# A change to a kernel

A Trainium2 kernel in raw Bass. Each change is traced through the code before it is run; then its result is given, and at the end why.

## The inputs

From the reference program:

~~~python
kernel_name = 'mk_recurrent_d1_jaxref_r8_2ecb94'
~~~

The reference program's inputs, by name, type and shape:

~~~text
L0_attn_hidden_states: float32 [8, 512, 256]
L0_attn_q_a_w: float32 [192, 256]
L0_attn_q_a_ln_w: float32 [192]
L0_attn_q_b_w: float32 [3072, 192]
L0_attn_kv_a_w: float32 [128, 256]
L0_attn_kv_a_ln_w: float32 [64]
L0_attn_kv_b_w: float32 [4096, 64]
L0_attn_o_w: float32 [256, 2048]
L0_ffn_w1: float32 [8, 256, 1024]
L0_ffn_b1: float32 [8, 1024]
L0_ffn_w2: float32 [8, 1024, 256]
L0_ffn_b2: float32 [8, 256]
~~~

## The kernel

This version passes the check below. Parts that the changes do not touch are left out, as marked.

~~~python
from contextlib import ExitStack
import numpy as np
import concourse.bass as bass
from concourse import mybir
FP32 = mybir.dt.float32
FP32R = mybir.dt.float32r
FP16 = mybir.dt.float16
ALU = mybir.AluOpType
ACT = mybir.ActivationFunctionType
P = 128
BATCH, SEQ, DIM = 8, 512, 256
TOKENS = BATCH * SEQ
HEADS, NOPE, ROPE, VDIM = 16, 128, 64, 128
QK = NOPE + ROPE
Q_LORA, KV_LORA = 192, 64
EXPERTS, FF = 8, 1024
CAP = SEQ // EXPERTS
# ... lines 18 to 20 left out
TILES = SEQ // P
KD = DIM // P
GROUPS = 4
GH = HEADS // GROUPS
HW = KV_LORA + ROPE
GW = GH * HW
LATENT = Q_LORA + KV_LORA + ROPE
# ... lines 28 to 40 stand in the diff
NEG = -3.0e38
def fp(ap):
    return ap.bitcast(FP32)
def build(nc, x, q_a_w, q_a_ln, q_b_w, kv_a_w, kv_a_ln, kv_b_w, o_w, w1, b1, w2, b2, cos_t, sin_t, out):
    z_dram = nc.dram_tensor("z_scratch", [TOKENS, DIM], FP32, kind="Internal").ap()
    xt_dram = nc.dram_tensor("xt_scratch", [P, 2, KD, TOKENS], FP32, kind="Internal").ap()
    ctx = ExitStack()
    with ctx:
        def sb(name, shape, dt=FP32, where=ctx):
            return where.enter_context(nc.sbuf_tensor(name, shape, dt))
# ... lines 51 to 57 stand in the diff
            wq_h=sb("wq_h", [P, 2, HEADS * HW], FP32R),
            wq_l=sb("wq_l", [P, 2, HEADS * HW], FP32R),
            wo_h=sb("wo_h", [P, HEADS // 2, DIM], FP32R),
            wo_l=sb("wo_l", [P, HEADS // 2, DIM], FP32R),
            b1t=sb("b1t", [P, EXPERTS * FT]),
        )
        with ExitStack() as two:
            xt_h = two.enter_context(nc.sbuf_tensor("xt_h", [P, KD, TOKENS], FP32R))
            xt_l = two.enter_context(nc.sbuf_tensor("xt_l", [P, KD, TOKENS], FP32R))
# ... lines 67 to 73 stand in the diff
            )
            with ExitStack() as own:
# ... lines 76 to 82 stand in the diff
            w2, b2):
    assert BATCH == PAIRS
    def sb(name, shape, dt=FP32):
# ... lines 86 to 92 stand in the diff
    mean_var = sb("mean_var", [P, TILES, 2])
    rstd = sb("rstd", [P, TILES])
    wa_in = sb("wa_in", [P, 3, DIM])
    b1_in = sb("b1_in", [EXPERTS * FT, P])
# ... lines 97 to 110 left out
    s_const = sem("constants_made")
# ... lines 112 to 135 left out
    def steps(engine, step, between=None):
# ... lines 137 to 145 left out
    with nc.Block() as block:
        @block.sync
        def _(sp):
            def step(b, odd, last):
# ... lines 150 to 157 left out
                sp.dma_start(wo_in[:, odd], o_rows[:, :, bass.ds(b * 2 * VDIM, 2 * VDIM)]).then_inc(s_w[odd], 16)
            steps(sp, step)
# ... lines 160 to 177 stand in the diff
                pool.tensor_scalar(rstd[:], mean_var[:, :, 1], LN_EPS, None, ALU.add).then_inc(s_eps, 1)
                pool.wait_ge(s_eps, b + 1)
                pool.tensor_tensor(rstd[:], rstd[:], minus_half[:, 0:TILES], ALU.pow).then_inc(s_rstd, 1)
# ... lines 181 to 183 left out
                pool.tensor_tensor(w, w, kv_ln[:, :].unsqueeze(1).to_broadcast([P, 4, KV_LORA]),
                                   ALU.mult).then_inc(s_gain, 1)
            steps(pool, step)
        @block.scalar
        def _(act):
# ... lines 189 to 200 left out
            for dst, src in small:
                act.dma_start(dst, src).then_inc(s_small, 16)
            act.wait_ge(s_small, 16 * SMALL)
            def step(b, odd, last):
# ... lines 205 to 209 left out
                for k in range(KD):
                    act.wait_ge(s_tr, KD * b + k + 1)
                    act.copy(xt_h[:, k, bass.ds(b * SEQ, SEQ)], norm_bank[odd][k][:, :]).then_inc(s_hi, 1)
# ... lines 213 to 215 left out
            def down():
                for k in range(KD):
                    act.wait_ge(s_job, k + 1)
                    act.copy(keep["wa_h"][:, k, :], down_bank(k)[:, 0:LATENT]).then_inc(s_job_hi, 1)
            steps(act, step, down)
        @block.vector
        def _(dve):
# ... lines 223 to 235 left out
            def step(b, odd, last):
# ... lines 237 to 254 left out
                for k in range(KD):
                    dve.wait_ge(s_hi, KD * b + k + 1)
                    dve.tensor_tensor(xt_l[:, k, bass.ds(b * SEQ, SEQ)], norm_bank[odd][k][:, :],
                                      fp(xt_h[:, k, bass.ds(b * SEQ, SEQ)]), ALU.subtract).then_inc(s_lo, 1)
# ... lines 259 to 262 left out
            def down():
# ... lines 264 to 267 left out
                dve.wait_ge(s_job, KD + 1)
                dve.tensor_copy(keep["b1t"][:, :], down_bank(KD)[:, 0:EXPERTS * FT]).then_inc(s_job_free, 1)
# ... lines 270 to 273 left out
        def _(pe):
            def step(b, odd, last):
# ... lines 276 to 278 left out
                if last:
                    pe.wait_ge(s_job_free, KD + 1)
# ... lines 281 to 296 left out
                for k in range(KD):
                    pe.wait_ge(s_lo, KD * b + k + 1)
# ... lines 299 to 308 left out
            def down():
                pe.wait_ge(s_small, 16 * SMALL)
                pe.wait_ge(s_query_free, 2 + BATCH - 2)
                for k in range(KD):
                    if k == 1:
                        pe.wait_ge(s_wot, 1 + BATCH - 1)
                    for i, rows in enumerate((P, P, ROPE)):
                        ins = pe.transpose(down_bank(k)[:, i * P:i * P + rows], wa_in[0:rows, i, k * P:(k + 1) * P],
                                           ident[0:rows, 0:rows])
                    ins.then_inc(s_job, 1)
# ... lines 319 to 332 stand in the diff
    act_h = sb("act_h", [P, 4, CAP * BATCH], FP32R)
    act_l = sb("act_l", [P, 4, CAP * BATCH], FP32R)
    z = sb("z", [P, TILES, DIM])
    up = bank[0:4]
# ... lines 337 to 342 stand in the diff
    s_w1s = sem("w1_split")
    s_w2s = sem("w2_split")
# ... lines 345 to 349 left out
    s_z = sem("z_ready")
# ... lines 351 to 354 left out
    with nc.Block() as block:
        @block.sync
        def _(sp):
            sp.wait_ge(s_w1, 16)
            sp.dma_start(w1_in[:, 1], w1_rows[:, 1]).then_inc(s_w1, 16)
            sp.wait_ge(s_w2s, FT)
            sp.dma_start(w2_in[:, :, :], w2_rows[:, 1]).then_inc(s_w2, 16)
            sp.sem_inc(s_zst, 32)
            def load(e):
                sp.wait_ge(s_w1, 16 * (e + 2))
                sp.wait_ge(s_w1s, FT * (e + 1))
                sp.dma_start(w1_in[:, bass.ds(e % 2, 1)].rearrange("p o k f -> p (o k) f"),
                             w1_rows[:, bass.ds((e + 2) % EXPERTS, 1)].rearrange("p e k f -> p (e k) f")) \
                    .then_inc(s_w1, 16)
# ... lines 369 to 390 stand in the diff
            return w1_in[:, bass.ds(e % 2, 1), :, k * P:(k + 1) * P]
        @block.scalar
        def _(act):
            def split_w1(e, k):
                act.wait_ge(s_w1, 16 * (e + 1))
                act.copy(w1_tile(w1_h, k).unsqueeze(1), w1_loaded(e, k)).then_inc(s_w1h, 1)
            def split_w2(loads, k):
                act.wait_ge(s_w2, 16 * loads)
                act.copy(w2_h[:, k, :], w2_in[:, k, :]).then_inc(s_w2h, 1)
# ... lines 400 to 404 left out
            with act.Fori(0, EXPERTS) as e:
                for k in range(FT + LAG + 1):
                    if k < FT:
                        act.wait_ge(s_up, FT * e + k + 1)
                        act.wait_ge(s_act, FT * e + k + 1)
                        act.activation(gelu[:, k % 2, :], up[k % 4][:, :], ACT.Gelu,
                                       bias=keep["b1t"][:, bass.ds(e * FT + k, 1)]).then_inc(s_gelu, 1)
# ... lines 412 to 416 left out
        def _(dve):
# ... lines 418 to 421 left out
            def split_w2(done, k):
                dve.wait_ge(s_w2h, done + k + 1)
# ... lines 424 to 426 left out
            dve.sem_inc(s_z, TILES)
            for k in range(FT):
# ... lines 429 to 435 stand in the diff
                        dve.wait_ge(s_gelu, 4 + FT * e + k + 1)
                        dve.wait_ge(s_down, FT * e + k + 1)
                        dve.tensor_copy(act_h[:, k % 4, :], gelu[:, k % 2, :]).then_inc(s_act_h, 1)
                        dve.wait_ge(s_act_h, FT * e + k + 1)
                        dve.tensor_tensor(act_l[:, k % 4, :], gelu[:, k % 2, :], fp(act_h[:, k % 4, :]),
                                          ALU.subtract).then_inc(s_act, 1)
                        split_w1(e + 1, k)
                    if k > LAG:
# ... lines 444 to 452 stand in the diff
            x_h = xt_h[:, :, :].rearrange("p k (b s) -> p k b s", s=SEQ)
            x_l = xt_l[:, :, :].rearrange("p k (b s) -> p k b s", s=SEQ)
            with pe.Fori(0, EXPERTS) as e:
                for k in range(FT + LAG):
                    if k < FT:
                        pe.wait_ge(s_w1s, FT * e + k + 1)
                        pe.wait_ge(s_gelu, FT * e + k + 1)
                        ps = up[k % 4][:, :].rearrange("p (b c) -> p b c", c=CAP)
# ... lines 461 to 467 left out
                    if k >= LAG:
# ... lines 469 to 471 left out
                        if j == 0:
                            pe.wait_ge(s_z, TILES * (e + 1))
# ... lines 474 to 481 left out
def attend(nc, own, bank, keep, xt_dram, z_dram, x, cos_t, sin_t, out):
    def sb(name, shape, dt=FP32):
# ... lines 484 to 492 stand in the diff
    q_lat = sb("q_lat", [P, 2, 2 * P])
    keys = sb("keys", [P, 2, HW])
    turn = sb("turn", [P, 2, 2, ROPE])
    qlt_h = sb("qlt_h", [P, 2, SEQ], FP32R)
# ... lines 497 to 500 left out
    q_tok = sb("q_tok", [P, TILES, GH, HW])
    q_turn = sb("q_turn", [P, 2, GH, ROPE])
# ... lines 503 to 515 left out
    x_res = sb("x_res", [P, TILES, DIM])
    gate = sb("gate", [P, TILES, DIM])
    tanh = sb("tanh", [P, TILES, DIM])
    result = sb("result", [P, TILES, DIM])
# ... lines 520 to 526 stand in the diff
    s_stored = sem("result_stored")
    s_projected = sem("output_projected")
# ... lines 529 to 539 left out
    s_work = sem("work_bank_ready")
    s_work_hi = sem("work_bank_copied_by_scalar")
    s_work_free = sem("work_bank_free")
# ... lines 543 to 547 left out
    s_qturn = sem("query_rotation_products_ready")
    s_qtok = sem("queries_turned")
    s_passed = sem("waits_passed")
    NEXT = [("latent", 0), ("latent", 1), ("flip", 0), ("latent", 2), ("flip", 1), ("latent", 3), ("flip", 2),
            ("flip", 3)] + [("query", (0, t)) for t in range(TILES)] + [("queryT", (0, j)) for j in range(GH)]
    plan = {step: ("mixedT", j) for j, step in enumerate(MIXED_TURN_STEPS)}
    for g in range(1, GROUPS):
        for steps, kind in ((QUERY_STEPS[g - 1], "query"), (QUERY_TURN_STEPS[g - 1], "queryT")):
            for i, step in enumerate(steps):
                assert step not in plan
                plan[step] = (kind, (g, i))
# ... lines 559 to 607 stand in the diff
            def latent(job, done, t):
                pool.wait_ge(s_work_hi, job + 1)
                pool.sem_inc(s_passed, 1)
                pool.tensor_scalar(rms[:, t % 2, :], mean_sq[:, t % 2, :], RMS_EPS, None, ALU.add).then_inc(s_eps, 1)
# ... lines 612 to 655 stand in the diff
                                   scale=float(Q_LORA) ** -0.5, accum_out=mean_sq[:, at % 2, 0:1])
                    ins = act.activation(q_lat[:, at % 2, Q_LORA:], ps[:, Q_LORA:Q_LORA + KV_LORA], ACT.Square,
                                         scale=float(KV_LORA) ** -0.5, accum_out=mean_sq[:, at % 2, 1:2])
                elif kind == "flip":
                    cols = slice(at * P, (at + 1) * P)
                    act.copy(qlt_h[:, :, cols], ps[:, 0:2 * P].rearrange("p (a c) -> p a c", a=2))
                    ins = act.copy(keyt_h[:, bass.ds(par, 1), cols], ps[:, 2 * P:3 * P].unsqueeze(1))
                elif kind == "query":
                    g, t = at
                    ins = act.copy(q_tok[:, t, :, :], ps[:, :].rearrange("p (h f) -> p h f", h=GH))
                elif kind == "queryT":
                    g, j = at
                    ins = act.copy(qt_h[:, g % 2, j, :], ps[:, :])
                else:
                    ins = act.copy(mt_h[:, at, :], ps[:, :])
# ... lines 671 to 678 stand in the diff
                        act.wait_ge(s_turned, 4 + UNITS * b + u + 1)
                        act.wait_ge(s_mix, UNITS * b + u + 1)
# ... lines 681 to 684 left out
                    if s < UNITS:
                        act.wait_ge(s_scores_free, 2 + UNITS * b + s + 1)
                        act.wait_ge(s_turned, UNITS * b + s + 1)
                        act.activation(probs[:, s % 4, 0:keys_of(s)], scores[:, s % 2, 0:keys_of(s)], ACT.Exp,
                                       scale=-1.0, bias=neg_max[:, s % 2:s % 2 + 1],
                                       accum_out=sums[:, s // TILES % 2, s % TILES:s % TILES + 1]) \
# ... lines 691 to 706 stand in the diff
                    dve.wait_ge(s_split, lat_done + t + 1)
                    dve.tensor_scalar(q_lat[:, t % 2, 0:Q_LORA], raw[:, t % 2, 0:Q_LORA], rms[:, t % 2, 0:1], None, ALU.mult)
                    dve.tensor_scalar(q_lat[:, t % 2, Q_LORA:], raw[:, t % 2, P:Q_LORA], rms[:, t % 2, 0:1], None, ALU.mult)
                    dve.tensor_scalar(keys[:, t % 2, 0:KV_LORA], raw[:, t % 2, Q_LORA:Q_LORA + KV_LORA],
                                      rms[:, t % 2, 1:2], None, ALU.mult)
                    src = raw[:, t % 2, Q_LORA + KV_LORA:]
                    dve.tensor_tensor(turn[:, t % 2, 0, :], src, cos[:, t, :], ALU.mult)
                    dve.tensor_tensor(turn[:, t % 2, 1, :].rearrange("p (a f) -> p a f", a=2),
                                      src.rearrange("p (a f) -> p a f", a=2)[:, ::-1, :],
                                      sin[:, t, :].rearrange("p (a f) -> p a f", a=2),
                                      ALU.mult).then_inc(s_turn, 1)
                    dve.wait_ge(s_turn, lat_done + t + 1)
                    dve.tensor_tensor(keys[:, t % 2, KV_LORA:], turn[:, t % 2, 0, :], turn[:, t % 2, 1, :],
                                      ALU.add).then_inc(s_keys, 1)
                    row = bass.ds(par * TILES + t, 1)
                    src = keys[:, t % 2, 0:KV_LORA].unsqueeze(1)
                    dve.tensor_scalar(lat[:, row, 0, :], src, C_SCALE, None, ALU.mult).then_inc(s_split, 1)
                    dve.wait_ge(s_split, 1 + lat_done + t + 1)
                    dve.scalar_tensor_tensor(lat[:, row, 1, :], src, C_SCALE, lat[:, row, 0, :], ALU.mult,
                                             ALU.subtract)
                    return
                dve.wait_ge(s_work_hi, index + 1)
                if kind == "flip":
                    cols = slice(at * P, (at + 1) * P)
                    dve.tensor_tensor(qlt_l[:, cols], ps[:, 0:P], fp(qlt_h[:, 0, cols]), ALU.subtract)
                    dve.tensor_tensor(qlt_h[64:P, 1, cols], ps[64:P, P:2 * P], fp(qlt_h[64:P, 1, cols]),
                                      ALU.subtract)
                    ins = dve.tensor_tensor(keyt_l[:, bass.ds(par, 1), cols], ps[:, 2 * P:3 * P].unsqueeze(1),
                                            fp(keyt_h[:, bass.ds(par, 1), cols]), ALU.subtract)
                elif kind == "queryT":
                    g, j = at
                    ins = dve.tensor_tensor(qt_l[:, g % 2, j, :], ps[:, :], fp(qt_h[:, g % 2, j, :]), ALU.subtract)
                else:
                    ins = dve.tensor_tensor(mt_l[:, at, :], ps[:, :], fp(mt_h[:, at, :]), ALU.subtract)
                ins.then_inc(s_work_free, 1)
            dve.wait_ge(s_rope, 32)
            for free, count in ((s_scores_free, 2), (s_pt, 2), (s_mix_free, 2), (s_result, TILES),
# ... lines 744 to 756 stand in the diff
                        dve.wait_ge(s_mix, 4 + UNITS * b + TILES * (h + 1))
                        dve.wait_ge(s_inv, HEADS * b + h + 1)
                        dve.wait_ge(s_mixed, HEADS * b + h + 1)
                        dve.tensor_tensor(mixed2[:, h % 2], mix_bank[h % 2][:, :]
                                          .rearrange("p (t a c) -> p t a c", a=2, c=KV_LORA),
                                          inv_sums[:, h % 2, :].unsqueeze(2).unsqueeze(3)
                                          .to_broadcast([P, TILES, 2, KV_LORA]), ALU.mult).then_inc(s_mix_free, 1)
                    if s < UNITS:
                        N = keys_of(s)
# ... lines 766 to 786 left out
                        dve.wait_ge(s_probs, 2 + UNITS * b + TILES * (h + 1))
                        dve.reciprocal(inv_sums[:, h % 2, :], sums[:, h % 2, :]).then_inc(s_inv, 1)
# ... lines 789 to 796 stand in the diff
                    dve.tensor_tensor(result[:, t, :], out_bank[t][:, 0:DIM], gate[:, t, :],
                                      ALU.mult).then_inc(s_projected_free, 1)
# ... lines 799 to 804 stand in the diff
                n = 0
                for (a_h, a_l), (w_h, w_l) in parts:
                    for a, w in ((a_h, w_h), (a_h, w_l), (a_l, w_h)):
# ... lines 808 to 817 stand in the diff
                    cols = slice(at * P, (at + 1) * P)
                    ins = three(ps[:, 0:LATENT],
                                [((xs[:, 0, k, cols], xs[:, 1, k, cols]), (keep["wa_h"][:, k, :], keep["wa_l"][:, k, :]))
                                 for k in range(KD)])
                elif kind == "flip":
                    pe.wait_ge(s_keys, lat_done * TILES + at + 1)
                    pe.transpose(ps[:, 0:P], q_lat[:, at % 2, 0:P], ident[:, :])
                    pe.transpose(ps[:, P:2 * P], q_lat[:, at % 2, P:], ident[:, :])
                    ins = pe.transpose(ps[:, 2 * P:3 * P], keys[:, at % 2, :], ident[:, :])
                elif kind == "query":
                    g, t = at
                    rows, cols = slice(t * P, (t + 1) * P), slice(g * GW, (g + 1) * GW)
                    wq_h, wq_l = keep["wq_h"], keep["wq_l"]
                    pairs = ((qlt_h[:, 0, rows], wq_h[:, 0, cols]), (qlt_h[:, 0, rows], wq_l[:, 0, cols]),
                             (qlt_l[:, rows], wq_h[:, 0, cols]),
                             (qlt_h[:, 1, rows], wq_h[:, 1, cols]), (qlt_h[:, 1, rows], wq_l[:, 1, cols]))
                    for i, (a, w) in enumerate(pairs):
                        ins = pe.matmul(ps[:, :], a, w, start=(i == 0), stop=(i == len(pairs) - 1))
                elif kind == "queryT":
                    g, j = at
                    if j == 0:
                        pe.wait_ge(s_qtok, 1 + q_done + TILES)
                    for t in range(TILES):
                        ins = pe.transpose(ps[:, t * P:(t + 1) * P], q_tok[:, t, j, :], ident[:, :])
                else:
                    pe.wait_ge(s_mixed, mixed_done + 2 * at + 2)
                    for t in range(TILES):
                        ins = pe.transpose(ps[:, t * P:(t + 1) * P], mixed[:, at % 2, t, :], ident[:, :])
                ins.then_inc(s_work, 1)
            pe.sem_inc(s_turned, 4)
# ... lines 848 to 861 stand in the diff
                    for j in pairs:
                        rows = slice(t * P, (t + 1) * P)
                        for i, (a, w) in enumerate(((mt_h, "wo_h"), (mt_h, "wo_l"), (mt_l, "wo_h"))):
# ... lines 865 to 867 left out
                for s in range(STEPS):
                    if s < UNITS:
# ... lines 870 to 876 stand in the diff
                        N = max(keys_of(s), 2 * P)
                        rows = slice(t * P, (t + 1) * P)
                        par = bass.ds(b % 2, 1)
                        ps = score_bank[s % 2][:, 0:N].unsqueeze(1)
                        three(ps, [((qt_h[:, g % 2, j, rows], qt_l[:, g % 2, j, rows]),
                                          (keyt_h[:, par, 0:N], keyt_l[:, par, 0:N]))]).then_inc(s_scores, 1)
# ... lines 883 to 893 left out
                    if 0 <= u < UNITS:
                        h, t = u // TILES, u % TILES
                        pe.wait_ge(s_pt, 2 + UNITS * b + u + 1)
                        if t == 0:
                            pe.wait_ge(s_mix_free, HEADS * b + h + 1)
                        for k in range(t + 1):
                            for i, pt in enumerate((pt_h, pt_l)):
                                ins = pe.matmul(mix_bank[h % 2][:, t * P:(t + 1) * P].unsqueeze(1), pt[:, u % 4, k, :],
                                                lat[:, bass.ds(b % 2 * TILES + k, 1), :, :]
                                                .rearrange("p o a c -> p o (a c)"),
                                                start=(k == 0 and i == 0), stop=(k == t and i == 1))
# ... lines 905 to 925 stand in the diff
    f32 = np.float32
    inv_freq = f32(1.0) / f32(ROPE_THETA) ** (np.arange(0, ROPE, 2, dtype=f32) / f32(ROPE))
    angle = np.outer(np.arange(SEQ, dtype=f32), inv_freq.astype(f32)).astype(f32)
    cos, sin = np.cos(angle), np.sin(angle)
# ... lines 930 to 943 left out
~~~

## The check

Each version is built for the chip and then run in the instruction-level simulator with its race detector on. The run must end, and the outputs must be finite and agree with the reference within bounds. A version can fail by a data race, a semaphore race, a deadlock, NaN or inf, wrong values, a read of memory that it has not written, or a refusal by the build. The simulator fills memory that was never written with NaN and refuses most reads of bytes that still belong to an earlier tile.

## Change 1, to the kernel above

~~~diff
--- before.py
+++ after.py
@@ -28,13 +28,13 @@
 PAIRS = HEADS // 2
 UNITS = HEADS * TILES
 FT = FF // P
-QUERY_STEPS = ((0, 2, 4, 6), (17, 19, 21, 23), (35, 37, 39, 41))
-QUERY_TURN_STEPS = ((10, 12, 14, 16), (26, 30, 32, 34), (46, 49, 50, 51))
-LATENT_DELAY = 3
-MIXED_TURN_STEPS = (20, 28, 36, 44, 55, 61, 66)
-NEXT_STEPS = ((25, ("latent", 0)), (29, ("latent", 1)), (42, ("flip", 0)), (43, ("latent", 2)), (47, ("flip", 1)),
-              (52, ("flip", 2)), (53, ("latent", 3)), (54, ("query", (0, 0))), (56, ("flip", 3)),
-              (57, ("query", (0, 1))), (59, ("query", (0, 2))), (60, ("query", (0, 3))),
+QUERY_STEPS = ((0, 1, 2, 6), (17, 19, 21, 23), (35, 38, 39, 41))
+QUERY_TURN_STEPS = ((10, 12, 14, 15), (26, 30, 32, 34), (46, 49, 50, 51))
+LATENT_DELAY = 2
+MIXED_TURN_STEPS = (22, 28, 36, 44, 55, 61, 66)
+NEXT_STEPS = ((25, ("latent", 0)), (29, ("latent", 1)), (42, ("flip", 0)), (43, ("latent", 2)),
+              (48, ("flip", 1)), (52, ("flip", 2)), (53, ("latent", 3)), (54, ("query", (0, 0))),
+              (56, ("flip", 3)), (57, ("query", (0, 1))), (59, ("query", (0, 2))), (60, ("query", (0, 3))),
               (63, ("queryT", (0, 0))), (64, ("queryT", (0, 1))), (65, ("queryT", (0, 2))), (67, ("queryT", (0, 3))))
 P_SCALE = 2.0 ** 12
 C_SCALE = 2.0 ** 8
@@ -51,7 +51,8 @@
         bank = [ctx.enter_context(nc.psum_tensor(f"bank{i}", [P, 512], FP32)) for i in range(8)]
         keep = dict(
             ident=sb("ident", [P, P]),
-            mask=sb("mask", [P, SEQ]),
+            xs=sb("xs", [P, 2, KD, SEQ], FP32R),
+            s_xs=ctx.enter_context(nc.semaphore("tokens_loaded")),
             minus_half=sb("minus_half", [P, TILES]),
             wa_h=sb("wa_h", [P, KD, LATENT], FP32R),
             wa_l=sb("wa_l", [P, KD, LATENT], FP32R),
@@ -67,7 +68,7 @@
             pre = dict(
                 w1_in=sb("w1_in", [P, 2, KD, FF], where=two),
                 w2_in=sb("w2_in", [P, FT, DIM], where=two),
-                b2_all=sb("b2_all", [P, EXPERTS, DIM], where=two),
+                b2_in=sb("b2_in", [P, 2, DIM], where=two),
                 s_w1=two.enter_context(nc.semaphore("w1_loaded")),
                 s_w2=two.enter_context(nc.semaphore("w2_loaded")),
                 s_b2=two.enter_context(nc.semaphore("b2_loaded")),
@@ -76,7 +77,7 @@
                 prepare(nc, own, bank, keep, pre, xt_h, xt_l, x, q_a_w, q_a_ln, q_b_w, kv_a_w, kv_a_ln, kv_b_w, o_w,
                         b1, w1, w2, b2)
             with ExitStack() as own:
-                experts(nc, own, bank, keep, pre, xt_h, xt_l, xt_dram, z_dram, w1, w2)
+                experts(nc, own, bank, keep, pre, xt_h, xt_l, xt_dram, z_dram, w1, w2, b2)
         with ExitStack() as own:
             attend(nc, own, bank, keep, xt_dram, z_dram, x, cos_t, sin_t, out)
 def prepare(nc, own, bank, keep, pre, xt_h, xt_l, x, q_a_w, q_a_ln, q_b_w, kv_a_w, kv_a_ln, kv_b_w, o_w, b1, w1,
@@ -86,7 +87,7 @@
         return own.enter_context(nc.sbuf_tensor(name, shape, dt))
     def sem(name):
         return own.enter_context(nc.semaphore(name))
-    ident, mask, minus_half = keep["ident"], keep["mask"], keep["minus_half"]
+    ident, minus_half = keep["ident"], keep["minus_half"]
     x_in = sb("x_in", [P, 2, TILES, DIM])
     xn = sb("xn", [P, TILES, DIM])
     stats = sb("stats", [P, TILES, 6])
@@ -160,18 +161,15 @@
             sp.dma_start(pre["w1_in"][:, 0], w1.rearrange("e (k p) f -> p e k f", p=P)[:, 0]).then_inc(pre["s_w1"], 16)
             sp.dma_start(pre["w2_in"][:, :, :], w2.rearrange("e (k p) n -> p e k n", p=P)[:, 0]) \
                 .then_inc(pre["s_w2"], 16)
-            sp.dma_start(pre["b2_all"][:, :, :], b2.unsqueeze(0).to_broadcast([P, EXPERTS, DIM])) \
-                .then_inc(pre["s_b2"], 16)
+            sp.dma_start(pre["b2_in"][:, :, :], b2[0:2, :].unsqueeze(0).to_broadcast([P, 2, DIM])) \
+                .then_inc(pre["s_b2"], 32)
         @block.gpsimd
         def _(pool):
             pool.memset(ident[:], 0.0).then_inc(s_const, 1)
-            pool.memset(mask[:], 0.0).then_inc(s_const, 1)
             pool.memset(minus_half[:], -0.5).then_inc(s_const, 1)
-            pool.wait_ge(s_const, 3)
+            pool.wait_ge(s_const, 2)
             pool.affine_select(out=ident[:], in_=ident[:], compare_op=ALU.not_equal, fill=1.0, base=0,
                                pattern=[[-1, P]], channel_multiplier=1).then_inc(s_const, 1)
-            pool.affine_select(out=mask[:, SEQ - P:], in_=mask[:, SEQ - P:], compare_op=ALU.is_ge, fill=NEG,
-                               base=0, pattern=[[-1, P]], channel_multiplier=1).then_inc(s_const, 1)
             def step(b, odd, last):
                 pool.wait_ge(s_var, b + 1)
                 pool.sem_inc(s_passed, 1)
@@ -319,14 +317,14 @@
                 pe.wait_ge(s_output_free, 1 + BATCH - 1)
                 pe.transpose(down_bank(KD)[:, 0:EXPERTS * FT], b1_in[:, :], ident[0:EXPERTS * FT, 0:EXPERTS * FT]) \
                     .then_inc(s_job, 1)
-            pe.wait_ge(s_const, 5)
+            pe.wait_ge(s_const, 3)
             steps(pe, step, down)
-def experts(nc, own, bank, keep, pre, xt_h, xt_l, xt_dram, z_dram, w1, w2):
+def experts(nc, own, bank, keep, pre, xt_h, xt_l, xt_dram, z_dram, w1, w2, b2):
     def sb(name, shape, dt=FP32):
         return own.enter_context(nc.sbuf_tensor(name, shape, dt))
     def sem(name):
         return own.enter_context(nc.semaphore(name))
-    w1_in, w2_in, b2_all = pre["w1_in"], pre["w2_in"], pre["b2_all"]
+    w1_in, w2_in, b2_in = pre["w1_in"], pre["w2_in"], pre["b2_in"]
     w1_h, w1_l = sb("w1_h", [P, KD, FF], FP32R), sb("w1_l", [P, KD, FF], FP32R)
     w2_h, w2_l = sb("w2_h", [P, FT, DIM], FP32R), sb("w2_l", [P, FT, DIM], FP32R)
     gelu = sb("gelu", [P, 2, CAP * BATCH])
@@ -337,6 +335,7 @@
     down = bank[4:8]
     LAG = 2
     s_w1, s_w2, s_b2 = pre["s_w1"], pre["s_w2"], pre["s_b2"]
+    s_xt_first = sem("first_tokens_stored")
     s_xt = sem("tokens_stored")
     s_w1h = sem("w1_hi_made")
     s_w2h = sem("w2_hi_made")
@@ -369,22 +368,31 @@
                 sp.wait_ge(s_w2s, FT * (e + 2))
                 sp.dma_start(w2_in[:, :, :], w2_rows[:, bass.ds((e + 2) % EXPERTS, 1)]
                              .rearrange("p e k n -> p (e k) n")).then_inc(s_w2, 16)
+            def store_tokens(b, stored):
+                for part, xt in enumerate((xt_h, xt_l)):
+                    sp.dma_start(xt_dram[:, part, :, bass.ds(b * SEQ, SEQ)], fp(xt[:, :, bass.ds(b * SEQ, SEQ)])) \
+                        .then_inc(stored, 16)
             def store(e):
-                for part, xt in enumerate((xt_h, xt_l)):
-                    sp.dma_start(xt_dram[:, part, :, bass.ds(e * SEQ, SEQ)], fp(xt[:, :, bass.ds(e * SEQ, SEQ)])) \
-                        .then_inc(s_xt, 16)
                 sp.wait_ge(s_z, TILES * (e + 2))
                 for o in range(2):
                     sp.dma_start(z_rows[o][:, bass.ds(e, 1)].rearrange("c e q d -> c (e q) d"),
                                  z[o * CAP:(o + 1) * CAP, :, :]).then_inc(s_zst, 16)
+            store_tokens(0, s_xt_first)
             with sp.Fori(0, EXPERTS - 1) as e:
                 load(e)
+                store_tokens(e + 1, s_xt)
                 store(e)
+                sp.dma_start(b2_in[:, bass.ds(e % 2, 1), :],
+                             b2[bass.ds((e + 2) % EXPERTS, 1), :].unsqueeze(0).to_broadcast([P, 1, DIM])).then_inc(s_b2, 16)
+            sp.wait_ge(s_xt_first, 32)
+            for part in range(2):
+                sp.dma_start(fp(keep["xs"][:, part, :, :]), xt_dram[:, part, :, 0:SEQ]).then_inc(keep["s_xs"], 16)
             store(EXPERTS - 1)
             sp.wait_ge(s_w1, 16 * (EXPERTS + 1))
             sp.wait_ge(s_w2, 16 * (EXPERTS + 1))
             sp.wait_ge(s_zst, 32 * (EXPERTS + 1))
-            sp.wait_ge(s_xt, 32 * EXPERTS)
+            sp.wait_ge(s_xt, 32 * (BATCH - 1))
+            sp.wait_ge(s_b2, 16 * (EXPERTS + 1))
         def w1_tile(w, k):
             return w[:, :, k * P:(k + 1) * P]
         def w1_loaded(e, k):
@@ -429,7 +437,6 @@
                 split_w1(0, k)
             for k in range(FT):
                 split_w2(0, k)
-            dve.wait_ge(s_b2, 16)
             with dve.Fori(0, EXPERTS) as e:
                 for k in range(FT + LAG + 1):
                     if k < FT:
@@ -444,9 +451,10 @@
                         split_w2(FT * (e + 1), k - LAG - 1)
                 dve.wait_ge(s_down, 4 + FT * (e + 1))
                 dve.wait_ge(s_zst, 32 * (e + 1))
+                dve.wait_ge(s_b2, 16 * (e + 2))
                 for t in range(TILES):
                     dve.tensor_tensor(z[:, t:t + 1, :], down[t][:, 0:DIM].unsqueeze(1),
-                                      b2_all[:, bass.ds(e, 1), :], ALU.add).then_inc(s_z, 1)
+                                      b2_in[:, bass.ds(e % 2, 1), :], ALU.add).then_inc(s_z, 1)
         @block.tensor
         def _(pe):
             pe.sem_inc(s_down, 4)
@@ -484,9 +492,9 @@
         return own.enter_context(nc.sbuf_tensor(name, shape, dt))
     def sem(name):
         return own.enter_context(nc.semaphore(name))
-    ident, mask = keep["ident"], keep["mask"]
+    ident, xs, s_xs = keep["ident"], keep["xs"], keep["s_xs"]
     cos, sin = sb("cos", [P, TILES, ROPE]), sb("sin", [P, TILES, ROPE])
-    xs = sb("xs", [P, 2, KD, SEQ], FP32R)
+    mask = sb("mask", [P, SEQ])
     raw = sb("raw", [P, 2, LATENT])
     mean_sq = sb("mean_sq", [P, 2, 2])
     rms = sb("rms", [P, 2, 2])
@@ -520,7 +528,7 @@
     score_bank, turned_bank, mix_bank, work_bank = bank[0:2], bank[2:4], bank[4:6], bank[6:8]
     out_bank = bank[0:4]
     s_rope = sem("rotation_tables_loaded")
-    s_xs = sem("tokens_loaded")
+    s_mask = sem("mask_made")
     s_res = sem("residual_and_gate_loaded")
     s_tanh = sem("tanh_ready")
     s_result = sem("result_ready")
@@ -559,49 +567,66 @@
     for step, job in NEXT_STEPS:
         assert step not in plan
         plan[step] = job
-    TAIL = [("mixedT", PAIRS - 1)] + [job for job in NEXT if job not in plan.values()]
-    beside = {step: (n, *plan[step]) for n, step in enumerate(sorted(plan))}
-    order = [plan[step] for step in sorted(plan)] + TAIL
-    JOBS, FIRST, TAIL_AT = len(order), len(NEXT), len(plan)
+    def jobs_of(last):
+        steps = [step for step in sorted(plan) if not (last and plan[step] in NEXT)]
+        return ({step: (n, *plan[step]) for n, step in enumerate(steps)},
+                [plan[step] for step in steps] + [("mixedT", PAIRS - 1)])
+    assert all(job in plan.values() for job in NEXT)
+    JOBS, FIRST = len(jobs_of(False)[1]), len(NEXT)
     LAG_T, LAG_M = 3, 5
     STEPS = UNITS + LAG_M + 1
     MIXED_STEPS = [TILES * h + LAG_M + 7 for h in range(HEADS - 1)] + [STEPS - 1]
     assert JOBS % 2 == 0 and FIRST % 2 == 0
     def vector_step(step):
-        return step + (LATENT_DELAY if beside[step][1] == "latent" else 1)
+        return step + (LATENT_DELAY if plan[step][0] == "latent" else 1)
     BY_SCALAR = ("latent", "query")
-    by_vector = [kind not in BY_SCALAR for kind, _ in order]
-    FIRST_FREED, FREED = sum(kind not in BY_SCALAR for kind, _ in NEXT), sum(by_vector)
+    START_BANKS = bank
+    def freed_of(jobs):
+        return sum(kind not in BY_SCALAR for kind, _ in jobs)
     def freed_first(n):
-        return sum(kind not in BY_SCALAR for kind, _ in NEXT[:n])
-    def freed(b, n):
-        return FIRST_FREED + FREED * b + sum(by_vector[:n])
-    def queries_freed(b, g, j):
-        return freed(b, 0) if g == 0 else freed(b, 1 + order.index(("queryT", (g, j))))
+        return freed_of(NEXT[:n])
+    def freed(b, n, order):
+        return freed_of(NEXT) + freed_of(jobs_of(False)[1]) * b + freed_of(order[:n])
+    def queries_freed(b, g, j, order):
+        return freed(b, 0, order) if g == 0 else freed(b, 1 + order.index(("queryT", (g, j))), order)
     def queries_done(b, g):
         return TILES * (GROUPS * b + (g - 1) % GROUPS + 1)
     def keys_of(u):
         return (u % TILES + 1) * P
+    def rotate(engine, job, done, t):
+        engine.wait_ge(s_work_hi, job + 1)
+        engine.wait_ge(s_qtok, done + t + 1)
+        src = q_tok[:, t, :, KV_LORA:]
+        engine.tensor_tensor(q_turn[:, 0], src, cos[:, t, :].unsqueeze(1).to_broadcast([P, GH, ROPE]),
+                           ALU.mult)
+        engine.tensor_tensor(q_turn[:, 1].rearrange("p h (a f) -> p h a f", a=2),
+                           src.rearrange("p h (a f) -> p h a f", a=2)[:, :, ::-1, :],
+                           sin[:, t, :].rearrange("p (a f) -> p a f", a=2).unsqueeze(1)
+                           .to_broadcast([P, GH, 2, ROPE // 2]), ALU.mult).then_inc(s_qturn, 1)
+        engine.wait_ge(s_qturn, done + t + 1)
+        engine.tensor_tensor(src, q_turn[:, 0], q_turn[:, 1], ALU.add).then_inc(s_qtok, 1)
     with nc.Block() as block:
         @block.sync
         def _(sp):
             sp.sem_inc(s_stored, 16)
-            for part in range(2):
-                sp.dma_start(fp(xs[:, part, :, :]), xt_dram[:, part, :, 0:SEQ]).then_inc(s_xs, 16)
             for table, values in ((cos, cos_t), (sin, sin_t)):
                 sp.dma_start(table[:, :, :], values.rearrange("(t p) f -> p t f", p=P)).then_inc(s_rope, 16)
-            with sp.Fori(0, BATCH) as b:
+            def batch(b, last):
                 rows = bass.ds(b * SEQ, SEQ)
                 sp.wait_ge(s_result, TILES * (b + 1))
                 sp.dma_start(x_res[:, :, :], x[rows, :].rearrange("(t p) d -> p t d", p=P)).then_inc(s_res, 16)
                 sp.dma_start(gate[:, :, :], z_dram[rows, :].rearrange("(t p) d -> p t d", p=P)).then_inc(s_res, 16)
-                sp.wait_ge(s_work, FIRST + JOBS * b)
-                for part in range(2):
-                    sp.dma_start(fp(xs[:, part, :, :]), xt_dram[:, part, :, bass.ds((b + 1) % BATCH * SEQ, SEQ)]) \
-                        .then_inc(s_xs, 16)
+                if not last:
+                    sp.wait_ge(s_work, FIRST + JOBS * b)
+                    for part in range(2):
+                        sp.dma_start(fp(xs[:, part, :, :]), xt_dram[:, part, :, bass.ds((b + 1) * SEQ, SEQ)]) \
+                            .then_inc(s_xs, 16)
                 sp.wait_ge(s_result, TILES * (b + 2))
                 sp.dma_start(out[rows, :].rearrange("(t p) d -> p t d", p=P), result[:, :, :]).then_inc(s_stored, 16)
-            sp.wait_ge(s_xs, 32 * (BATCH + 1))
+            with sp.Fori(0, BATCH - 1) as b:
+                batch(b, False)
+            batch(BATCH - 1, True)
+            sp.wait_ge(s_xs, 32 * BATCH)
             sp.wait_ge(s_stored, 16 * (BATCH + 1))
         @block.gpsimd
         def _(pool):
@@ -612,44 +637,37 @@
                 pool.wait_ge(s_eps, done + t + 1)
                 pool.tensor_tensor(rms[:, t % 2, :], rms[:, t % 2, :], keep["minus_half"][:, 0:2],
                                    ALU.pow).then_inc(s_rms, 1)
-            def query(job, done, t):
-                pool.wait_ge(s_work_hi, job + 1)
-                pool.wait_ge(s_qtok, done + t + 1)
-                src = q_tok[:, t, :, KV_LORA:]
-                pool.tensor_tensor(q_turn[:, 0], src, cos[:, t, :].unsqueeze(1).to_broadcast([P, GH, ROPE]),
-                                   ALU.mult)
-                pool.tensor_tensor(q_turn[:, 1].rearrange("p h (a f) -> p h a f", a=2),
-                                   src.rearrange("p h (a f) -> p h a f", a=2)[:, :, ::-1, :],
-                                   sin[:, t, :].rearrange("p (a f) -> p a f", a=2).unsqueeze(1)
-                                   .to_broadcast([P, GH, 2, ROPE // 2]), ALU.mult).then_inc(s_qturn, 1)
-                pool.wait_ge(s_qturn, done + t + 1)
-                pool.tensor_tensor(src, q_turn[:, 0], q_turn[:, 1], ALU.add).then_inc(s_qtok, 1)
+            pool.memset(mask[:], 0.0).then_inc(s_mask, 1)
+            pool.wait_ge(s_mask, 1)
+            pool.affine_select(out=mask[:, SEQ - P:], in_=mask[:, SEQ - P:], compare_op=ALU.is_ge, fill=NEG,
+                               base=0, pattern=[[-1, P]], channel_multiplier=1).then_inc(s_mask, 1)
             pool.sem_inc(s_qtok, 1)
-            pool.wait_ge(s_rope, 32)
             pool.sem_inc(s_mixed, 2)
             for n, (kind, at) in enumerate(NEXT):
                 if kind == "latent":
                     latent(n, 0, at)
-                elif kind == "query":
-                    query(n, 0, at[1])
-            with pool.Fori(0, BATCH) as b:
+            pool.wait_ge(s_rope, 32)
+            def batch(b, last):
+                beside, order = jobs_of(last)
                 for s in range(STEPS):
                     if s in beside:
                         n, kind, at = beside[s]
                         if kind == "latent":
                             latent(FIRST + JOBS * b + n, TILES * (b + 1), at)
                         elif kind == "query":
-                            query(FIRST + JOBS * b + n, queries_done(b, at[0]), at[1])
+                            rotate(pool, FIRST + JOBS * b + n, queries_done(b, at[0]), at[1])
                     if s in MIXED_STEPS:
                         h = MIXED_STEPS.index(s)
                         pool.wait_ge(s_mix_free, 2 + HEADS * b + h + 1)
                         pool.tensor_tensor(mixed[:, h // 2 % 2, :, h % 2 * KV_LORA:(h % 2 + 1) * KV_LORA], mixed2[:, h % 2, :, 0, :],
                                            mixed2[:, h % 2, :, 1, :], ALU.add).then_inc(s_mixed, 1)
+            with pool.Fori(0, BATCH - 1) as b:
+                batch(b, False)
+            batch(BATCH - 1, True)
         @block.scalar
         def _(act):
-            def take(index, n, kind, at, par):
+            def take(index, ps, kind, at, par):
                 act.wait_ge(s_work, index + 1)
-                ps = work_bank[n % 2]
                 if kind == "latent":
                     act.copy(raw[:, at % 2, :], ps[:, 0:LATENT])
                     act.activation(q_lat[:, at % 2, 0:Q_LORA], ps[:, 0:Q_LORA], ACT.Square,
@@ -671,8 +689,9 @@
                 ins.then_inc(s_work_hi, 1)
             act.sem_inc(s_probs, 2)
             for n, (kind, at) in enumerate(NEXT):
-                take(n, n, kind, at, 0)
-            with act.Fori(0, BATCH) as b:
+                take(n, START_BANKS[n % 8], kind, at, 0)
+            def batch(b, last):
+                beside, order = jobs_of(last)
                 for s in range(STEPS):
                     u = s - LAG_T
                     if 0 <= u < UNITS:
@@ -691,16 +710,18 @@
                             .then_inc(s_probs, 1)
                     if s in beside:
                         n, kind, at = beside[s]
-                        take(FIRST + JOBS * b + n, n, kind, at, (b + 1) % 2)
+                        take(FIRST + JOBS * b + n, work_bank[n % 2], kind, at, (b + 1) % 2)
                     if s == UNITS:
                         act.wait_ge(s_res, 32 * (b + 1))
                         act.activation(tanh[:, :, :], gate[:, :, :], ACT.Tanh, scale=0.5).then_inc(s_tanh, 1)
-                for n, (kind, at) in enumerate(TAIL, TAIL_AT):
-                    take(FIRST + JOBS * b + n, n, kind, at, None)
+                for n, (kind, at) in enumerate(order[len(beside):], len(beside)):
+                    take(FIRST + JOBS * b + n, work_bank[n % 2], kind, at, None)
+            with act.Fori(0, BATCH - 1) as b:
+                batch(b, False)
+            batch(BATCH - 1, True)
         @block.vector
         def _(dve):
-            def take(index, n, kind, at, par, lat_done):
-                ps = work_bank[n % 2]
+            def take(index, ps, kind, at, par, lat_done):
                 if kind == "latent":
                     t = at
                     dve.wait_ge(s_rms, lat_done + t + 1)
@@ -744,13 +765,17 @@
                                 (s_projected_free, TILES), (s_split, 1)):
                 dve.sem_inc(free, count)
             for n, (kind, at) in enumerate(NEXT):
-                if kind != "query":
-                    take(n, n, kind, at, 0, 0)
-            with dve.Fori(0, BATCH) as b:
+                if kind == "query":
+                    rotate(dve, n, 0, at[1])
+                else:
+                    take(n, START_BANKS[n % 8], kind, at, 0, 0)
+            dve.wait_ge(s_mask, 2)
+            def batch(b, last):
+                beside, order = jobs_of(last)
                 def beside_step(s):
                     if s in beside and beside[s][1] != "query":
                         n, kind, at = beside[s]
-                        take(FIRST + JOBS * b + n, n, kind, at, (b + 1) % 2, TILES * (b + 1))
+                        take(FIRST + JOBS * b + n, work_bank[n % 2], kind, at, (b + 1) % 2, TILES * (b + 1))
                 for s in range(STEPS):
                     if s in MIXED_STEPS:
                         h = MIXED_STEPS.index(s)
@@ -789,8 +814,8 @@
                     if s == UNITS + 2:
                         dve.wait_ge(s_tanh, b + 1)
                         dve.scalar_tensor_tensor(gate[:, :, :], tanh[:, :, :], 1.0, gate[:, :, :], ALU.add, ALU.mult)
-                for n, (kind, at) in enumerate(TAIL, TAIL_AT):
-                    take(FIRST + JOBS * b + n, n, kind, at, None, None)
+                for n, (kind, at) in enumerate(order[len(beside):], len(beside)):
+                    take(FIRST + JOBS * b + n, work_bank[n % 2], kind, at, None, None)
                 dve.wait_ge(s_stored, 16 * (b + 1))
                 for t in range(TILES):
                     dve.wait_ge(s_projected, TILES * b + t + 1)
@@ -799,6 +824,9 @@
                     dve.wait_ge(s_projected_free, TILES * (b + 1) + t + 1)
                     dve.scalar_tensor_tensor(result[:, t, :], result[:, t, :], 0.5, x_res[:, t, :], ALU.mult,
                                              ALU.add).then_inc(s_result, 1)
+            with dve.Fori(0, BATCH - 1) as b:
+                batch(b, False)
+            batch(BATCH - 1, True)
         @block.tensor
         def _(pe):
             def three(ps, parts):
@@ -808,10 +836,9 @@
                         ins = pe.matmul(ps, a, w, start=(n == 0), stop=(n == 3 * len(parts) - 1))
                         n += 1
                 return ins
-            def make(index, bank_free, n, kind, at, lat_done, q_done, mixed_done=None):
+            def make(index, bank_free, ps, kind, at, lat_done, q_done, mixed_done=None):
                 if bank_free is not None:
                     pe.wait_ge(*bank_free)
-                ps = work_bank[n % 2]
                 if kind == "latent":
                     if at == 0:
                         pe.wait_ge(s_xs, 32 * (lat_done + 1))
@@ -848,14 +875,15 @@
             pe.sem_inc(s_mix, 4)
             for n, (kind, at) in enumerate(NEXT):
                 bank_free = None
-                if n >= 2:
-                    bank_free = (s_work_hi, n - 1) if NEXT[n - 2][0] in BY_SCALAR else (s_work_free, freed_first(n - 1))
-                make(n, bank_free, n, kind, at, 0, 0)
-            with pe.Fori(0, BATCH) as b:
+                if n >= 8:
+                    bank_free = (s_work_hi, n - 7) if NEXT[n - 8][0] in BY_SCALAR else (s_work_free, freed_first(n - 7))
+                make(n, bank_free, START_BANKS[n % 8], kind, at, 0, 0)
+            def batch(b, last):
+                beside, order = jobs_of(last)
                 def bank_free(n):
-                    if n >= 2 and not by_vector[n - 2]:
+                    if n >= 2 and order[n - 2][0] in BY_SCALAR:
                         return s_work_hi, FIRST + JOBS * b + n - 1
-                    return s_work_free, freed(b, n - 1) if n >= 1 else freed(b, 0) - 1
+                    return s_work_free, freed(b, n - 1, order) if n >= 1 else freed(b, 0, order) - 1
                 def q_done(kind, at):
                     return queries_done(b, at[0]) if kind == "queryT" else None
                 def project(t, pairs):
@@ -870,7 +898,7 @@
                         h, t = s // TILES, s % TILES
                         g, j = h // GH, h % GH
                         if t == 0:
-                            pe.wait_ge(s_work_free, queries_freed(b, g, j))
+                            pe.wait_ge(s_work_free, queries_freed(b, g, j, order))
                         if s < 2:
                             pe.wait_ge(s_projected_free, TILES * b + s + 1)
                         pe.wait_ge(s_scores_free, UNITS * b + s + 1)
@@ -905,21 +933,24 @@
                         ins.then_inc(s_mix, 1)
                     if s in beside:
                         n, kind, at = beside[s]
-                        make(FIRST + JOBS * b + n, bank_free(n), n, kind, at, b + 1, q_done(kind, at), 2 + HEADS * b)
+                        make(FIRST + JOBS * b + n, bank_free(n), work_bank[n % 2], kind, at, b + 1, q_done(kind, at), 2 + HEADS * b)
                     t = s - (STEPS - TILES)
                     if t >= 0:
                         if t == 0:
-                            pe.wait_ge(s_work_free, freed(b, 1 + order.index(("mixedT", PAIRS - 3))))
+                            pe.wait_ge(s_work_free, freed(b, 1 + order.index(("mixedT", PAIRS - 3)), order))
                         pe.wait_ge((s_scores_free, s_pt)[t // 2], 2 + UNITS * (b + 1) - 1 + t % 2)
                         project(t, range(PAIRS - 2))
-                for n, (kind, at) in enumerate(TAIL, TAIL_AT):
-                    make(FIRST + JOBS * b + n, bank_free(n), n, kind, at, None, q_done(kind, at), 2 + HEADS * b)
-                pe.wait_ge(s_work_free, freed(b, TAIL_AT))
+                for n, (kind, at) in enumerate(order[len(beside):], len(beside)):
+                    make(FIRST + JOBS * b + n, bank_free(n), work_bank[n % 2], kind, at, None, q_done(kind, at), 2 + HEADS * b)
+                pe.wait_ge(s_work_free, freed(b, len(order) - 1, order))
                 for t in range(TILES):
                     project(t, [PAIRS - 2])
-                pe.wait_ge(s_work_free, freed(b, TAIL_AT + 1))
+                pe.wait_ge(s_work_free, freed(b, len(order), order))
                 for t in range(TILES):
                     project(t, [PAIRS - 1]).then_inc(s_projected, 1)
+            with pe.Fori(0, BATCH - 1) as b:
+                batch(b, False)
+            batch(BATCH - 1, True)
 _INS = ["L0_attn_hidden_states", "L0_attn_q_a_w", "L0_attn_q_a_ln_w", "L0_attn_q_b_w", "L0_attn_kv_a_w",
         "L0_attn_kv_a_ln_w", "L0_attn_kv_b_w", "L0_attn_o_w", "L0_ffn_w1", "L0_ffn_b1", "L0_ffn_w2", "L0_ffn_b2"]
 def rope_tables():
~~~

### Trace

1. Hunks in order.
- Step tables: QUERY_STEPS, QUERY_TURN_STEPS, MIXED_TURN_STEPS and NEXT_STEPS move; LATENT_DELAY 3 to 2.
- `keep`: mask out, `xs` and `s_xs` in. `pre`: `b2_all` (8 experts) becomes `b2_in` (2 slots).
- prepare: mask code leaves; `s_const` thresholds 3/5 become 2/3; the b2 load increments by 32.
- experts: `store_tokens`, `s_xt_first`, rotating b2 loads, first `xs` load.
- attend: mask made here; `jobs_of(last)`; the batch loop runs 7 times plus a peeled last batch; the start uses all 8 banks (`START_BANKS`, wait on job n-8 instead of n-2); `rotate` runs on the vector engine at the start.

2. Space. `xs` is 2*2*512*4 = 8192 B; mask is 2048 B; b2 shrinks from 8192 to 2048 B. In prepare and experts: +8192 - 2048 - 6144 = 0. In attend, xs and mask swap places, so 0 again.

3. `s_const`. Two memsets, then `wait_ge(s_const, 2)`, one select, total 3; the tensor engine waits for 3. Mask in attend: memset, wait 1, select, total 2; `dve.wait_ge(s_mask, 2)` comes before the batches. Closed.

4. b2 slots. The first load adds 32. Vector wait `16 * (e + 2)`: e=0 needs 32; e=1 needs 48, from the load issued after `s_z >= 4*(0+2)`, which expert 0's four adds meet. e=7 needs 144 = 32 + 7*16. Slot e%2 is overwritten only after `store(e)` has waited for expert e's z, hence for the reads of that slot. The load of e=1 is issued only after the vector engine has passed 48, so increments of two loads never mix. The last wait of 144 drains them. Closed.

5. Tokens. `store_tokens(0, s_xt_first)` gives 32; then e+1 = 1..7 gives 224 = 32*7. The `xs` load follows `wait_ge(s_xt_first, 32)`, the sum of both stores, and adds 32 to `s_xs`; the first latent waits for 32. Batches 0..6 add 32 each, 256 in all, matching `32 * BATCH`. Overwriting xs waits for `FIRST + JOBS * b`, behind the latents that read it. Closed.

6. Plan. The steps are distinct: 12 + 12 + 7 + 16 = 47, and the tail job makes JOBS = 48, even. The last batch has 31 + 1 = 32. Latents land on the vector engine two steps later (43 to 45); the scalar copy and pool rms of step 43 precede that. Step 45 also carries mixedT from 44; the dispatch lines are left out. `mixed` slot 0 is filled again at step 28, after the vector take of mixedT 0 at 23. No fault found.

7. `rotate` on the vector engine. Its operands have three free dims, as does the existing `mixed2` product on that engine; all lie in SBUF at partition 0. `dve.wait_ge(s_rope, 32)` stands before. `s_qtok` goes 1 to 5; the pool's first rotate in batch 0 waits for 4+0+1 = 5, so `q_turn` is free by then. Closed.

8. Start banks, for PSUM reuse. n=8 waits `s_work_hi >= 1`, n=9 `>= 2`, n=10 `s_work_free >= freed_first(3) = 1`, n=11 `s_work_hi >= 4`, n=12 to 15 `s_work_free >= 2`, `s_work_hi >= 6`, `s_work_free >= 3` and `4`. Each releases the job eight before on the same bank. Batch 0 then waits `s_work_free >= 8` at step 0 before using banks 0 to 5, and jobs 0 and 1 wait for 7 and 8. Bank reuse is sound.

9. Did the old n-2 wait order anything besides banks? NEXT is L0 L1 F0 L2 F1 L3 F2 F3 Q0..Q3 T0..T3 (indices 0 to 15). The "query" branch of `make` reads `qlt_h[:, 0, rows]`, `qlt_l[:, rows]`, `qlt_h[:, 1, rows]` and is printed whole: it has no wait of its own. Those rows are written by flip t: `act.copy(qlt_h[:, :, cols], ...)` and two vector subtracts into `qlt_l` and `qlt_h[64:P, 1, cols]`.

10. Before the change, Q0 (n=8) waited on F2's `s_work_free >= 3`, and Q1 (n=9) on F3's `>= 4`; Q2 and Q3 follow on the same queue. All four flips were therefore ordered before their readers.

11. Now. Could another wait cover it? The strongest earlier one is F3's `pe.wait_ge(s_keys, 4)`. The vector engine performs L0 L1 F0 L2 F1 L3 F2 F3, so keys of L3 put F0 and F1 behind it. Q0 and Q1 are covered. Through pool's `s_rms` it also orders the scalar engine up to job 5 (L3), not job 6.

12. Q2 (n=10) waits only `s_work_free >= 1`; F2's release is the third. Q2 reads columns 256:384 of `qlt_h` and `qlt_l`, which F2 writes on the scalar and vector engines. Q3 waits `s_work_hi >= 4`, while F3 needs `s_work_hi` 8 and `s_work_free` 4. Neither order exists. T0's wait on `s_qtok >= 5` comes after the query matmuls.

13. Timing. Q0 and Q1 put ten 512-column matmuls in front of Q2, so F2 may usually finish first and values may be right; F3 is tighter. The Trainium skill states that engines run unsynchronised except through semaphores, so duration gives no order here.

14. In the batches: Q0 at 54 has n-2 = flip 2 at 52; Q1 at 57 follows mixedT of 55; Q2 at 59 has n-2 = flip 3 at 56; Q3 comes after it. Ordered there, so the lapse is confined to the start.

15. Peeled batch. `freed(b, len(order) - 1, order)` covers mixedT 6 and `len(order)` covers mixedT 7; the bases use JOBS of full batches, right for b=7. Closed.

16. Weighing. The single fault found is the unordered read of `qlt_h`/`qlt_l` by start queries 2 and 3 against the writes of flips 2 and 3. It is missing on every schedule as an ordering, and a race detector should report it before any value is compared. If the detector judged only by actual times, the kernel could pass. The forecast is a data race.

Verdict before the run: it fails with a data race (chance of passing: 17 in 100).

### Result

The version failed with a data race.

~~~text
RaceCondition: Single-core race (core 0)
READ(qlt_h) without proper synchronization with prior op WRITE(qlt_h) which is Activation instruction #276, but this READ is only synchronized with Activation instructions through #275.
Prior Instruction I-2090 : ACT TensorCopy wait:S[work_bank_ready]>=7 out=[dt.float32r@qlt_h_set+256:[[1024, 128], [512, 2], [1, 128]]] in=[dt.float32@bank6_set:[[512, 128], [1, 256]]] 
Current Instruction I-4991 :  PE Matmult wait:S[work_bank_free]>=1 out=[dt.float32@bank2_set:[[512, 128], [1, 512]]] in=[dt.float32r@wq_h_set:[[4096, 128], [1, 512]], dt.float32r@qlt_h_set+256:[[1024, 128], [1, 128]]] start_tensor_calc=True stop_tensor_calc=False tile_size=(128, 128) tile_position=(0, 0) 
~~~

## Trying a fix

Step 12 found this. I-2090, waiting `work_bank_ready` >= 7, is flip 2's scalar copy into `qlt_h` from column 256; I-4991, the matmul into bank2 waiting `work_bank_free` >= 1, is start query 2. Each start query needs its own flip's release: 1, 2, 3, 4.

~~~diff
--- before.py
+++ after.py
@@ -878,4 +878,6 @@
                 if n >= 8:
                     bank_free = (s_work_hi, n - 7) if NEXT[n - 8][0] in BY_SCALAR else (s_work_free, freed_first(n - 7))
+                if kind == "query":
+                    pe.wait_ge(s_work_free, freed_first(NEXT.index(("flip", at[1])) + 1))
                 make(n, bank_free, START_BANKS[n % 8], kind, at, 0, 0)
             def batch(b, last):
~~~

Queries 2 and 3 now wait for `s_work_free` 3 and 4. The vector engine posts these after the flip's subtracts, which themselves follow the scalar copy, so both writers are covered. No cycle arises: the flips need only tensor work queued earlier. Counts and space stay the same. The remaining risk is a fault hidden behind this one, in the left-out dispatch of the moved steps or in the token loads. Chance of passing: 87 in 100.

The patched version passed the check.

The pass bears out the missing order; the patched version was not run on a chip. The patch cures the fault and gives up the unsafe overlap of start queries 2 and 3 with their flips. The release also follows the flip's `keyt_l` subtract, which the queries do not read. "Each start query needs its own flip's release" claims too much: `s_keys` >= 4 already covers flips 0 and 1, so waits 1 and 2 are redundant. No run had wait 3 without wait 4, so the need for wait 4 rests on the code. The batches still lean on bank waits.

## Why change 1 failed

In the passing kernel the wait for bank reuse protected these bytes by accident: job 8 waited for flip 2's release and job 9 for flip 3's, and jobs 10 and 11 followed on the queue.

The deciding rule is the one that the Trainium skill states under Trainium Architecture: engines run in parallel and synchronize only through semaphores. A chip could read `qlt_h` too early; how often timing hides it was not run.

The trace in hindsight. Steps 9 to 12 decided it, and they hold. The run settles the doubt in steps 13 and 16 whether ten earlier matmuls would hide the gap: the checker asks for an ordering. Query 3 against flip 3, and the `qlt_l` reads, were not reported because the first pair ended the run; the waits in the patched version cover them. Step 6 could not see the dispatch lines, and the failing run ended before it could test them. The patched version ran the batches to the end, so its pass speaks for the moved steps as well.

To carry over. When a start-up phase gets more PSUM banks and its reuse wait moves from two jobs back to eight, list the data each job reads and check which wait still orders the writer.
